# Ordering of the GpSimd pick-and-spread copies, and the SP loop's order of stores and W0 loads

A Trainium2 kernel in raw Bass, reviewed for correctness before it was run.

## The reference

~~~python
import numpy as np
import jax
import jax.numpy as jnp
def _softmax(x, axis=-1):
    return jax.nn.softmax(x, axis=axis)
def _gelu(x):
    return jax.nn.gelu(x, approximate=True)
def _silu(x):
    return jax.nn.silu(x)
def _sigmoid(x):
    return jax.nn.sigmoid(x)
def _layernorm(x, axis=-1, eps=1e-05):
    m = jnp.mean(x, axis=axis, keepdims=True)
    v = jnp.var(x, axis=axis, keepdims=True)
    return (x - m) / jnp.sqrt(v + eps)
def _scatter_add(tgt, idx, src, axis=0):
    return tgt.at[idx].add(src)
def _segment_sum(src, seg, n):
    return jax.ops.segment_sum(src, seg, n)
kernel_name = 'mk_cond_resid_d2_seqx_r2_c5e634'
def setup_inputs(seed: int=0):
    np.random.seed(seed)
    _w = jnp.asarray
    def _rec_inputs():
        import jax
        import jax.numpy as jnp
        _rk = jax.random.key(seed)
        x = -7.109e-05 + 0.9999 * jax.random.normal(jax.random.fold_in(_rk, 1), (128, 128, 1024), jnp.float32)
        _lenS = 128 - jax.random.randint(jax.random.fold_in(_rk, 7), (128,), 0, max(1, 128 // 4) + 1, jnp.int32)
        _lenS2 = 128 - jax.random.randint(jax.random.fold_in(_rk, 8), (128,), 0, max(1, 128 // 4) + 1, jnp.int32)
        itok_B_1_198 = jax.random.randint(jax.random.fold_in(_rk, 11), (128,), 1, 199, jnp.int32)
        itok_B_0_7 = jax.random.randint(jax.random.fold_in(_rk, 12), (128,), 0, 8, jnp.int32)
        fside_8xS_0 = -0.00162727 + 0.0609077 * jax.random.normal(jax.random.fold_in(_rk, 13), (8, 128), jnp.float32)
        return (x, itok_B_1_198, itok_B_0_7, fside_8xS_0)
    x, itok_B_1_198, itok_B_0_7, fside_8xS_0 = _rec_inputs()
    def _L0_cond_setup():
        import jax, jax.numpy as jnp
        import numpy as np
        B, C, T = (128, 128, 1024)
        S, D = (200, 128)
        key = jax.random.key(seed)
        k1, k2, k3 = jax.random.split(key, 3)
        x = jax.random.normal(k1, (B, C, T), dtype=jnp.float32)
        conditions = jax.random.randint(k2, (B,), 0, S, dtype=jnp.int64)
        weights = jax.random.normal(k3, (S, C, D), dtype=jnp.float32) / jnp.sqrt(jnp.float32(C))
        return {'x': x, 'conditions': conditions, 'weights': weights}
    _L0_cond_all = _L0_cond_setup()
    _L0_cond_in = {k: v for k, v in _L0_cond_all.items() if k in ('weights',)}
    del _L0_cond_all
    def _L1_cond_setup():
        import jax, jax.numpy as jnp
        import numpy as np
        B, C, T = (64, 128, 1024)
        D, N = (128, 8)
        key = jax.random.key(seed)
        k_x, k_s, k_w, k_b = jax.random.split(key, 4)
        scale = 1.0 / np.sqrt(C)
        x = jax.random.normal(k_x, (B, C, T), dtype=jnp.float32)
        subjects = jax.random.randint(k_s, (B,), 0, N, dtype=jnp.int64)
        weights = jax.random.normal(k_w, (N, C, D), dtype=jnp.float32) * scale
        bias = jax.random.normal(k_b, (N, D), dtype=jnp.float32) * scale
        return {'x': x, 'subjects': subjects, 'weights': weights, 'bias': bias}
    _L1_cond_all = _L1_cond_setup()
    _L1_cond_in = {k: v for k, v in _L1_cond_all.items() if k in ('weights',)}
    del _L1_cond_all
    return {'x': x, 'itok_B_1_198': itok_B_1_198, 'itok_B_0_7': itok_B_0_7, 'fside_8xS_0': fside_8xS_0, 'L0_cond_weights': _L0_cond_in['weights'], 'L1_cond_weights': _L1_cond_in['weights']}
def reference(x, itok_B_1_198, itok_B_0_7, fside_8xS_0, L0_cond_weights, L1_cond_weights):
    import jax
    import jax.numpy as jnp
    def _L0_cond_ref(x, conditions, weights):
        import jax, jax.numpy as jnp
        import numpy as np
        B, C, T = (128, 128, 1024)
        S, D = (200, 128)
        w = weights[conditions]
        return jnp.einsum('bct,bcd->bdt', x, w)
    def _L1_cond_ref(x, subjects, weights, bias):
        import jax, jax.numpy as jnp
        import numpy as np
        B, C, T = (64, 128, 1024)
        D, N = (128, 8)
        w = weights[subjects]
        b = bias[subjects]
        out = jnp.einsum('bct,bcd->bdt', x, w)
        out = out + b[:, :, None]
        return out
    x = x + _L0_cond_ref(x, itok_B_1_198, L0_cond_weights)
    x = x + _L1_cond_ref(x, itok_B_0_7, L1_cond_weights, fside_8xS_0)
    return x
_drawn_inputs = setup_inputs
def setup_inputs(seed=0):
    import zlib
    import numpy as np
    out = dict(_drawn_inputs(seed))
    spreads = {}
    factors = {}
    for name, (base, spread) in spreads.items():
        noise = np.random.default_rng([zlib.crc32(name.encode()), seed]).standard_normal(out[name].shape)
        drawn = base * np.exp(spread * noise) if base else spread * noise
        out[name] = jnp.asarray(drawn.astype(out[name].dtype))
    for name, factor in factors.items():
        out[name] = (out[name] * factor).astype(out[name].dtype)
    return out
~~~

## The kernel before

This version failed with a data race:

~~~text
RaceCondition: Serialization hazard (Pool instruction with Q7 core 2 reading SBUF partitions 32-47 then Pool instruction with Q7 core 0 reading SBUF partitions 32-47): the earlier instruction is Pool instruction #10 and engine Pool is only synchronized with Pool instructions through #8 when the current instruction issues; two Q7 cores both reading, or both writing, the same 16 SBUF partitions at the same time can corrupt data and hang the Pool engine (seen on trn2 hardware). Make the Pool engine wait for the earlier instruction's completion before it issues the current one.
Earlier instruction:
I-965 :  PL TensorCopy out=[dt.float32@j_pick_set+129:[[2064, 128], [1, 129]]] in=[dt.float32@j_all_set:R[Pool_tmp_970][[1032, 128], [1, 129]]] 
Current instruction:
I-977 :  PL TensorCopy out=[dt.float32@w0_home_set:R[Pool_tmp_982][[16384, 32], [1, 256]]] in=[dt.float32@w0_land_set+131072:[[4096, 32], [256, 2], [1, 128]]]  update:S[w0_spread]++1
~~~

~~~python
from contextlib import ExitStack
import concourse.bass as bass
from concourse import mybir
F32 = mybir.dt.float32
I32 = mybir.dt.int32
ALU = mybir.AluOpType
ACT = mybir.ActivationFunctionType
def conditioned_residual_kernel(nc, x, cond, w0_t, w1_bias, out):
    NQ, C, QB, T = x.shape
    B = NQ * QB
    N0, ROWS, _ = w0_t.shape
    C = x.shape[1]
    D = C
    KQ = 32
    KH = C // ROWS
    LAND = slice(KQ, KQ + ROWS)
    N1 = w1_bias.shape[1]
    assert C == 128 and ROWS == 2 * KQ and KH == 2
    PAIR = 2
    RING = 8
    QUAD = QB // PAIR
    QUADS = RING // QUAD
    PAIRS = B // PAIR
    ROUNDS = PAIRS // RING
    LAST = RING - 1
    ROUND_B = RING * PAIR
    HALF = T // 2
    MB = 2
    YB = 2
    AHEAD = QUADS - 1
    BY_PAIR = 2
    Y_FREE = ROUND_B // YB
    assert QUADS == 4 and QUAD == 2 and PAIRS % RING == 0 and HALF <= 512 and RING % MB == 0 and ROUND_B % YB == 0 and YB == PAIR
    with ExitStack() as ctx:
        def sb(name, shape, dt=F32):
            return ctx.enter_context(nc.sbuf_tensor(name, shape, dt))
        def sem(name):
            return ctx.enter_context(nc.semaphore(name))
        xy = sb("xy", [C, RING, PAIR, T])
        w0_land = sb("w0_land", [C, RING, PAIR, KH, D])
        w0_home = sb("w0_home", [C, B, D])
        w0_pick = sb("w0_pick", [C, RING, PAIR, D])
        j_all = sb("j_all", [C, N1, D + 1])
        j_pick = sb("j_pick", [C, RING, PAIR, D + 1])
        m_sb = sb("m_sb", [C, RING, PAIR, D])
        eye = sb("eye", [C, D])
        need_words = sb("need_words", [1, B], I32)
        cond_words = sb("cond_words", [1, 2, B], I32)
        home_words = sb("home_words", [1, B], I32)
        cond0_row = sb("cond0_row", [1, B])
        cond0_col = sb("cond0_col", [B, 1])
        ones = sb("ones", [1, B])
        batch_less_b = sb("batch_less_b", [B, B])
        same = sb("same", [B, B])
        same_batch = sb("same_batch", [B, B])
        home_less_b = sb("home_less_b", [B, 1])
        y_ps = ctx.enter_context(nc.psum_tensor("y_ps", [D, YB, 2, HALF], F32))
        m_ps = ctx.enter_context(nc.psum_tensor("m_ps", [C, MB, 512], F32))
        home_ps = ctx.enter_context(nc.psum_tensor("home_ps", [1, 512], F32))
        cond0_ps = ctx.enter_context(nc.psum_tensor("cond0_ps", [B, 512], F32))
        cond_loaded = sem("cond_loaded")
        ones_ready = sem("ones_ready")
        cond0_row_ready = sem("cond0_row_ready")
        cond0_spread = sem("cond0_spread")
        batch_counted = sem("batch_counted")
        home_step = sem("home_step")
        home_turned = sem("home_turned")
        home_ready = sem("home_ready")
        w1_loaded = sem("w1_loaded")
        x_loaded = [sem(f"x_loaded{q}") for q in range(QUADS)]
        w0_loaded = [sem(f"w0_loaded{s}") for s in range(RING)]
        last_pair_loaded = sem("last_pair_loaded")
        stored = [sem(f"stored{q}") for q in range(QUADS)]
        eye_cleared = sem("eye_cleared")
        eye_ready = sem("eye_ready")
        j_ready = sem("j_ready")
        w0_spread = sem("w0_spread")
        picked = sem("picked")
        product_ready = sem("product_ready")
        m_ready = [sem(f"m_ready{s}") for s in range(MB)]
        y_ready = sem("y_ready")
        left_out = [sem(f"left_out{s}") for s in range(YB)]
        right_out = [sem(f"right_out{s}") for s in range(YB)]
        def half(h):
            return slice(h * HALF, (h + 1) * HALF)
        def slots(q):
            return xy[:, q * QUAD:(q + 1) * QUAD, :, :].rearrange("c s k t -> c (s k t)")
        def quad_of(t, r, q):
            return t[bass.ds(r * QUADS + q, 1), :, :, :].rearrange("n c k t -> (n c) (k t)")
        def pair_of(t, n, s):
            return t[n, :, (s % QUAD) * PAIR:(s % QUAD + 1) * PAIR, :].rearrange("c k t -> c (k t)")
        def stored_once(r, q):
            return r * 16 + (16 if q < BY_PAIR else 0)
        def x_loaded_once(r, q):
            return r * 16 + (32 if q == 0 else 16)
        def y_free(r, b):
            return r * (ROUND_B // YB) + Y_FREE + b // YB
        def y_out(r, b):
            return y_free(r, b) + 1
        def m_made(r, s):
            return r * (RING // MB) + s // MB + 1
        def pick_free(r, s):
            return r * (ROUND_B // YB) + s + 1
        block = ctx.enter_context(nc.Block())
        @block.sync
        def _(sp):
            def words_of(words, last, why):
                return nc.values_load_multi_w_load_instructions(
                    words, engines=(mybir.EngineType.SP,), min_val=0, max_val=last,
                    skip_runtime_bounds_check_because=why)[1]
            def index_words(b):
                return words_of(cond_words[0:1, 0, b], N0 - 1,
                                "the reference indexes a table of N0 rows with each of these cond words")
            def load_one(s, k, i, needed):
                sp.dma_start(w0_land[LAND, s, k, :, :].rearrange("p h c -> p (h c)"),
                             w0_t[bass.ds(i, 1), :, :].rearrange("n p f -> (n p) f"),
                             cond=needed).then_inc(w0_loaded[s], 16)
            def load_w0_first(q, x_between=None):
                i_of = index_words(slice(q * QB, (q + 1) * QB))
                for k in range(QB):
                    if k == PAIR and x_between:
                        x_between()
                    load_one(q * QUAD + k // PAIR, k % PAIR, i_of[k], None)
            def load_w0(r, s, pairs=1):
                sp.wait_ge(picked, r * RING + (s + pairs - RING))
                for n in range(s, s + pairs):
                    sp.wait_ge(w0_loaded[n], r * (PAIR * 16))
                b = r * ROUND_B + s * PAIR
                i_of = index_words(bass.ds(b, pairs * PAIR))
                needed = words_of(need_words[0:1, bass.ds(b, pairs * PAIR)], 1,
                                  "each word of need is the 0 or 1 of a comparison")
                for k in range(pairs * PAIR):
                    load_one(s + k // PAIR, k % PAIR, i_of[k], needed[k])
            def load_quad(r, q):
                sp.dma_start(slots(q), quad_of(x, r, q)).then_inc(x_loaded[q], 16)
            def load_pair(n, s, loaded):
                sp.dma_start(xy[:, s, :, :].rearrange("c k t -> c (k t)"), pair_of(x, n, s)).then_inc(loaded, 16)
            def wait_out(r, s):
                for k in range(PAIR):
                    b = s * PAIR + k
                    sp.wait_ge(left_out[b % YB], y_out(r, b))
                    sp.wait_ge(right_out[b % YB], y_out(r, b))
            def store_quad(r, q):
                wait_out(r, q * QUAD + QUAD - 1)
                sp.dma_start(quad_of(out, r, q), slots(q)).then_inc(stored[q], 16)
            def store_pair(r, s):
                wait_out(r, s)
                sp.dma_start(pair_of(out, r * QUADS + s // QUAD, s), xy[:, s, :, :].rearrange("c k t -> c (k t)"))\
                  .then_inc(stored[s // QUAD], 16)
            def load_quad_again(r, q):
                sp.wait_ge(stored[q], stored_once(r, q))
                load_quad(r, q)
            def load_w0_of(r, q):
                load_w0(r, q * QUAD, QUAD)
            sp.dma_start(j_all[:].rearrange("c n d -> c (n d)"), w1_bias.rearrange("c n d -> c (n d)"))\
              .then_inc(w1_loaded, 16)
            load_pair(0, 0, x_loaded[0])
            sp.wait_ge(cond_loaded, 16)
            load_w0_first(0, lambda: load_pair(0, 1, x_loaded[0]))
            for q in range(1, QUADS):
                load_quad(0, q)
                load_w0_first(q)
            sp.wait_ge(home_ready, 2)
            load_w0(1, 0)
            store_pair(0, 0)
            load_w0(1, 1)
            store_pair(0, 1)
            load_w0(1, 2)
            store_pair(0, 2)
            store_pair(0, 3)
            load_quad_again(1, 0)
            load_w0(1, 3)
            store_quad(0, 2)
            load_quad_again(1, 1)
            load_w0_of(1, 2)
            store_quad(0, 3)
            load_quad_again(1, 2)
            load_w0_of(1, 3)
            with sp.Fori(1, ROUNDS - 1) as r:
                for q in range(QUADS - 1, 2 * QUADS - 1):
                    now = (r + q // QUADS, q % QUADS)
                    after = (r + (q + 1) // QUADS, (q + 1) % QUADS)
                    load_w0_of(*after)
                    store_quad(r + (q - AHEAD) // QUADS, (q - AHEAD) % QUADS)
                    load_quad_again(*now)
            store_quad(ROUNDS - 1, 0)
            sp.wait_ge(stored[QUADS - 1], stored_once(ROUNDS - 1, QUADS - 1))
            load_pair(NQ - 1, LAST - 1, x_loaded[QUADS - 1])
            load_pair(NQ - 1, LAST, last_pair_loaded)
            for q in range(1, QUADS - 1):
                store_quad(ROUNDS - 1, q)
            store_pair(ROUNDS - 1, LAST - 1)
            for k in range(PAIR):
                b = LAST * PAIR + k
                sp.wait_ge(left_out[b % YB], y_out(ROUNDS - 1, b))
                sp.wait_ge(right_out[b % YB], y_out(ROUNDS - 1, b))
                sp.dma_start(out[NQ - 1, :, QB - PAIR + k, :], xy[:, LAST, k, :]).then_inc(stored[QUADS - 1], 16)
            for q in range(QUADS - 1):
                sp.wait_ge(stored[q], stored_once(ROUNDS, q))
            sp.wait_ge(stored[QUADS - 1], stored_once(ROUNDS, QUADS - 1) + 32)
        @block.gpsimd
        def _(pool):
            def words_of(words, last, why):
                return nc.values_load_multi_w_load_instructions(
                    words, engines=(mybir.EngineType.Pool,), min_val=0, max_val=last,
                    skip_runtime_bounds_check_because=why)[1]
            def pick_quad(r, q):
                b = bass.ds(r * ROUND_B + q * QB, QB)
                j_of = words_of(cond_words[0:1, 1, b], N1 - 1,
                                "the reference indexes a table of N1 rows with each of these cond words")
                home_of = words_of(home_words[0:1, b], B - 1,
                                   "a home is the number of the first batch with the same w0, so it is below B")
                pool.wait_ge(left_out[YB - 1], pick_free(r, q * QUAD + QUAD - 1))
                pool.wait_ge(right_out[YB - 1], pick_free(r, q * QUAD + QUAD - 1))
                for p in range(QUAD):
                    s = q * QUAD + p
                    for k in range(PAIR):
                        nc.gpsimd.tensor_copy(
                            j_pick[:, s, k, :],
                            j_all[:, bass.ds(j_of[p * PAIR + k], 1), :].rearrange("c n d -> c (n d)"))
                    pool.wait_ge(w0_loaded[s], r * (PAIR * 16) + PAIR * 16)
                    for g in range(ROWS // KQ):
                        for h in range(KH):
                            k_of = slice((g * KH + h) * KQ, (g * KH + h + 1) * KQ)
                            nc.gpsimd.tensor_copy(
                                w0_home[k_of, bass.ds(r * ROUND_B + s * PAIR, PAIR), :],
                                w0_land[KQ + g * KQ:KQ + (g + 1) * KQ, s, :, h, :]).then_inc(w0_spread, 1)
                    pool.wait_ge(w0_spread, r * (RING * C // KQ) + (s + 1) * (C // KQ))
                    for k in range(PAIR):
                        last = nc.gpsimd.tensor_copy(
                            w0_pick[:, s, k, :],
                            w0_home[:, bass.ds(home_of[p * PAIR + k], 1), :].rearrange("k b c -> k (b c)"))
                    last.then_inc(picked, 1)
            nc.gpsimd.memset(eye[:], 0.0).then_inc(eye_cleared, 1)
            pool.wait_ge(eye_cleared, 1)
            nc.gpsimd.affine_select(out=eye[:], in_=eye[:], compare_op=ALU.not_equal, fill=1.0, base=0,
                                    pattern=[[-1, D]], channel_multiplier=1).then_inc(eye_ready, 1)
            nc.gpsimd.iota(batch_less_b[:], pattern=[[1, B]], base=-B, channel_multiplier=0,
                           allow_small_or_imprecise_dtypes=True).then_inc(batch_counted, 1)
            pool.wait_ge(cond_loaded, 16)
            pool.wait_ge(j_ready, 1)
            pool.wait_ge(home_ready, 2)
            with pool.Fori(0, ROUNDS) as r:
                for q in range(QUADS):
                    pick_quad(r, q)
        @block.tensor
        def _(pe):
            def product(r, s):
                pe.wait_ge(picked, r * RING + (s + 1))
                for k in range(PAIR):
                    last = nc.tensor.matmul(m_ps[:, s % MB, k * D:(k + 1) * D], w0_pick[:, s, k, :],
                                            j_pick[:, s, k, 0:D], start=True, stop=True)
                last.then_inc(product_ready, 1)
            def results(r, s, k):
                b = s * PAIR + k
                if k == 0:
                    if s % QUAD == 0:
                        pe.wait_ge(x_loaded[s // QUAD], x_loaded_once(r, s // QUAD))
                    if s == LAST:
                        pe.wait_ge(last_pair_loaded, r * 16 + 16)
                    pe.wait_ge(m_ready[s % MB], m_made(r, s))
                for h in range(2):
                    pe.wait_ge((left_out, right_out)[h][b % YB], y_free(r, b))
                    nc.tensor.matmul(y_ps[:, b % YB, h, :], m_sb[:, s, k, :], xy[:, s, k, half(h)],
                                     start=True, stop=True).then_inc(y_ready, 1)
            pe.wait_ge(ones_ready, 1)
            pe.wait_ge(cond0_row_ready, 1)
            nc.tensor.matmul(cond0_ps[:, 0:B], ones[:], cond0_row[:], start=True, stop=True)
            nc.tensor.matmul(cond0_ps[:, B:B + 1], cond0_row[:], ones[0:1, 0:1], start=True, stop=True)\
              .then_inc(cond0_spread, 1)
            pe.wait_ge(eye_ready, 1)
            pe.wait_ge(home_step, 4)
            nc.tensor.matmul(home_ps[0:1, 0:B], home_less_b[:], eye[:], start=True, stop=True)\
              .then_inc(home_turned, 1)
            with pe.Fori(0, ROUNDS) as r:
                product(r, 0)
                for s in range(RING):
                    results(r, s, 0)
                    if s < LAST:
                        product(r, s + 1)
                    results(r, s, 1)
        @block.vector
        def _(dve):
            nc.vector.memset(ones[:], 1.0).then_inc(ones_ready, 1)
            for n in range(YB):
                nc.vector.sem_inc(left_out[n], Y_FREE)
                nc.vector.sem_inc(right_out[n], Y_FREE)
            nc.vector.sem_inc(last_pair_loaded, (ROUNDS - 1) * 16)
            dve.wait_ge(cond_loaded, 16)
            nc.vector.tensor_copy(cond0_row[:], cond_words[:, 0, :]).then_inc(cond0_row_ready, 1)
            dve.wait_ge(cond0_spread, 1)
            nc.vector.tensor_copy(cond0_col[:], cond0_ps[:, B:B + 1]).then_inc(home_step, 1)
            dve.wait_ge(home_step, 1)
            nc.vector.tensor_scalar(same[:], cond0_ps[:, 0:B], cond0_col[:], None, ALU.is_equal).then_inc(home_step, 1)
            dve.wait_ge(home_step, 2)
            dve.wait_ge(batch_counted, 1)
            nc.vector.tensor_tensor(same_batch[:], same[:], batch_less_b[:], ALU.mult).then_inc(home_step, 1)
            dve.wait_ge(home_step, 3)
            nc.vector.tensor_reduce(home_less_b[:], same_batch[:], mybir.AxisListType.X, ALU.min)\
              .then_inc(home_step, 1)
            dve.wait_ge(w1_loaded, 16)
            dve.wait_ge(eye_ready, 1)
            nc.vector.tensor_tensor(j_all[:, :, 0:D], j_all[:, :, 0:D],
                                    eye[:].rearrange("c (o d) -> c o d", o=1).to_broadcast([C, N1, D]), ALU.add)\
              .then_inc(j_ready, 1)
            dve.wait_ge(home_turned, 1)
            nc.vector.tensor_tensor(need_words[:], home_ps[0:1, 0:B], batch_less_b[0:1, :], ALU.is_equal)\
              .then_inc(home_ready, 1)
            nc.vector.tensor_scalar(home_words[:], home_ps[0:1, 0:B], float(B), None, ALU.add)\
              .then_inc(home_ready, 1)
            def sum_m(r, s):
                dve.wait_ge(picked, r * RING + (s + 1))
                dve.wait_ge(product_ready, r * RING + (s + 1))
                nc.vector.tensor_tensor(m_sb[:, s, :, :],
                                        m_ps[:, s % MB, 0:PAIR * D].rearrange("c (k d) -> c k d", k=PAIR),
                                        j_pick[:, s, :, 0:D], ALU.add).then_inc(m_ready[s % MB], 1)
            def left(r, s, k):
                b = s * PAIR + k
                dve.wait_ge(y_ready, r * (2 * ROUND_B) + (2 * b + 1))
                nc.vector.tensor_scalar(xy[:, s, k, half(0)], y_ps[:, b % YB, 0, :], j_pick[:, s, k, D:D + 1], None,
                                        ALU.add).then_inc(left_out[b % YB], 1)
            with dve.Fori(0, ROUNDS) as r:
                sum_m(r, 0)
                for s in range(RING):
                    left(r, s, 0)
                    if s < LAST:
                        sum_m(r, s + 1)
                    left(r, s, 1)
        @block.scalar
        def _(act):
            def right(r, s, k):
                b = s * PAIR + k
                if k == 0:
                    act.wait_ge(picked, r * RING + (s + 1))
                act.wait_ge(y_ready, r * (2 * ROUND_B) + (2 * b + 2))
                nc.scalar.activation(xy[:, s, k, half(1)], y_ps[:, b % YB, 1, :], ACT.Identity,
                                     bias=j_pick[:, s, k, D:D + 1]).then_inc(right_out[b % YB], 1)
            act.dma_start(cond_words[:].rearrange("o f b -> o (f b)"), cond).then_inc(cond_loaded, 16)
            with act.Fori(0, ROUNDS) as r:
                for s in range(RING):
                    for k in range(PAIR):
                        right(r, s, k)
def kernel(x, itok_B_1_198, itok_B_0_7, fside_8xS_0, L0_cond_weights, L1_cond_weights):
    import numpy as np
    import concourse.bacc as bacc
    from concourse.bass_utils import run_bass_kernel_spmd
    nc = bacc.Bacc("TRN2", target_bir_lowering=False, num_devices=1)
    x = np.asarray(x)
    B, C, T = x.shape
    QB = 4
    x_quads = np.ascontiguousarray(x.reshape(B // QB, QB, C, T).transpose(0, 2, 1, 3))
    arrays = {
        "x": x_quads,
        "cond": np.concatenate([np.asarray(itok_B_1_198), np.asarray(itok_B_0_7)]).reshape(1, -1),
        "w0_t": np.ascontiguousarray(np.asarray(L0_cond_weights).transpose(0, 2, 1).reshape(-1, 2, 2, 32, C)
                                     .transpose(0, 1, 3, 2, 4)).reshape(-1, 64, 2 * C),
        "w1_bias": np.concatenate([np.asarray(L1_cond_weights).transpose(1, 0, 2),
                                   np.asarray(fside_8xS_0).T[:, :, None]], axis=2),
    }
    aps = [nc.dram_tensor(name, a.shape, mybir.dt.from_np(a.dtype), kind="ExternalInput").ap()
           for name, a in arrays.items()]
    out = nc.dram_tensor("out", x_quads.shape, mybir.dt.from_np(x.dtype), kind="ExternalOutput").ap()
    conditioned_residual_kernel(nc, *aps, out)
    result = run_bass_kernel_spmd(nc, [arrays], core_ids=[0])
    return np.ascontiguousarray(result.results[0]["out"].transpose(0, 2, 1, 3)).reshape(B, C, T)
~~~

## The change

The kernel computes (I+W0)(I+W1) per batch, applies it to x and adds a bias, streaming x through a ring of eight pairs. This version makes GpSimd wait on a new semaphore `j_picked` after the `j_pick` copies, so that the 32-partition spread copies start only when every Q7 core has finished the 128-partition copies. In the SP steady loop the store of a quad now comes before the W0 load into the same quad's landing slots, so the store's waits also protect those slots and the explicit wait on `picked` is dropped there. The prologue keeps that wait through `load_w0_next`.

~~~diff
--- before.py
+++ after.py
@@ -73,8 +73,9 @@
         stored = [sem(f"stored{q}") for q in range(QUADS)]
         eye_cleared = sem("eye_cleared")
         eye_ready = sem("eye_ready")
         j_ready = sem("j_ready")
+        j_picked = sem("j_picked")
         w0_spread = sem("w0_spread")
         picked = sem("picked")
         product_ready = sem("product_ready")
         m_ready = [sem(f"m_ready{s}") for s in range(MB)]
@@ -121,17 +122,19 @@
                     if k == PAIR and x_between:
                         x_between()
                     load_one(q * QUAD + k // PAIR, k % PAIR, i_of[k], None)
             def load_w0(r, s, pairs=1):
-                sp.wait_ge(picked, r * RING + (s + pairs - RING))
                 for n in range(s, s + pairs):
                     sp.wait_ge(w0_loaded[n], r * (PAIR * 16))
                 b = r * ROUND_B + s * PAIR
                 i_of = index_words(bass.ds(b, pairs * PAIR))
                 needed = words_of(need_words[0:1, bass.ds(b, pairs * PAIR)], 1,
                                   "each word of need is the 0 or 1 of a comparison")
                 for k in range(pairs * PAIR):
                     load_one(s + k // PAIR, k % PAIR, i_of[k], needed[k])
+            def load_w0_next(s, pairs=1):
+                sp.wait_ge(picked, s + pairs)
+                load_w0(1, s, pairs)
             def load_quad(r, q):
                 sp.dma_start(slots(q), quad_of(x, r, q)).then_inc(x_loaded[q], 16)
             def load_pair(n, s, loaded):
                 sp.dma_start(xy[:, s, :, :].rearrange("c k t -> c (k t)"), pair_of(x, n, s)).then_inc(loaded, 16)
@@ -160,29 +163,29 @@
             for q in range(1, QUADS):
                 load_quad(0, q)
                 load_w0_first(q)
             sp.wait_ge(home_ready, 2)
-            load_w0(1, 0)
+            load_w0_next(0)
             store_pair(0, 0)
-            load_w0(1, 1)
+            load_w0_next(1)
             store_pair(0, 1)
-            load_w0(1, 2)
+            load_w0_next(2)
             store_pair(0, 2)
             store_pair(0, 3)
             load_quad_again(1, 0)
-            load_w0(1, 3)
+            load_w0_next(3)
             store_quad(0, 2)
             load_quad_again(1, 1)
-            load_w0_of(1, 2)
+            load_w0_next(4, QUAD)
             store_quad(0, 3)
             load_quad_again(1, 2)
-            load_w0_of(1, 3)
+            load_w0_next(6, QUAD)
             with sp.Fori(1, ROUNDS - 1) as r:
                 for q in range(QUADS - 1, 2 * QUADS - 1):
                     now = (r + q // QUADS, q % QUADS)
                     after = (r + (q + 1) // QUADS, (q + 1) % QUADS)
+                    store_quad(r + (q - AHEAD) // QUADS, (q - AHEAD) % QUADS)
                     load_w0_of(*after)
-                    store_quad(r + (q - AHEAD) // QUADS, (q - AHEAD) % QUADS)
                     load_quad_again(*now)
             store_quad(ROUNDS - 1, 0)
             sp.wait_ge(stored[QUADS - 1], stored_once(ROUNDS - 1, QUADS - 1))
             load_pair(NQ - 1, LAST - 1, x_loaded[QUADS - 1])
@@ -214,11 +217,13 @@
                 pool.wait_ge(right_out[YB - 1], pick_free(r, q * QUAD + QUAD - 1))
                 for p in range(QUAD):
                     s = q * QUAD + p
                     for k in range(PAIR):
-                        nc.gpsimd.tensor_copy(
+                        last = nc.gpsimd.tensor_copy(
                             j_pick[:, s, k, :],
                             j_all[:, bass.ds(j_of[p * PAIR + k], 1), :].rearrange("c n d -> c (n d)"))
+                    last.then_inc(j_picked, 1)
+                    pool.wait_ge(j_picked, r * RING + (s + 1))
                     pool.wait_ge(w0_loaded[s], r * (PAIR * 16) + PAIR * 16)
                     for g in range(ROWS // KQ):
                         for h in range(KH):
                             k_of = slice((g * KH + h) * KQ, (g * KH + h + 1) * KQ)
~~~

## The check

The check is the build for the chip, then a run in the instruction-level simulator with its race detector on. The run must end, and the outputs must be finite and agree with the reference within bounds. The ways it can end:

A. it passes
B. a data race: two accesses to the same memory (SBUF, PSUM or DRAM) that nothing orders, a PSUM bank conflict among them
C. a semaphore race: a wait that different increments can meet, or an increment or clear that is not ordered with a wait and can change what the wait sees
D. deadlock or hang: instructions wait on each other for ever, whether the build finds the cycle, the simulator stops, or the run times out
E. NaN or inf turns up in an output or on the way
F. wrong values: finite, but they differ from the reference by more than the check allows
G. a read of memory that was never written or still holds another tile's data, or an access out of bounds
H. the build refuses the kernel: no space, an operand or instruction that the hardware rules do not allow, or a check of the builder such as low-precision accumulation
I. the chip stops the program with an error

## The review, before the run

**GpSimd cores.** The reported pair was a 128-partition `j_pick` copy (core 2 reads 32-47) followed by the first spread copy (core 0 reads 32-47). Now `last.then_inc(j_picked, 1)` sits on the second `j_pick` copy, and `pool.wait_ge(j_picked, r * RING + (s + 1))` precedes the spread. There is one increment per pair and eight per round, so the wait asks for exactly the increment just issued. The previous pair's `w0_pick` copies come earlier on the same queue, so the wait covers them too.

**The four spread copies among themselves.** No wait separates them. Copies 1 and 2 both read partitions 32-63, and write 0-31 and 32-63. Copies 3 and 4 both read 64-95, and write 64-95 and 96-127.
- If cores followed output partitions, copy 1 (core 0) and copy 2 (core 2) would both read 32-47 unordered, which is the same hazard again.
- The tool message says core 0 reads 32-47, so cores do not follow input partitions.
- The Trainium skill's "GPSIMD Engine Reference" gives only cores 0 and 1 reach into all four quadrants. Under output numbering, copy 4 would need core 6 to read 64-79, which it cannot reach.
- Counting cores from the operand's start is the consistent reading. Every 32-partition copy then runs on cores 0 and 1, in program order.

This place deserves the least trust, since the earlier run stopped before copy 2.

**Spread to pick.** `w0_spread` gets 4 per pair and 32 per round. The wait is `r * 32 + (s + 1) * 4`, so all four writes land before the 128-partition reads of `w0_home`. Going from `w0_pick` to the next `j_pick`, both use the same core for the same partitions.

**`w0_land` reuse without `picked`.** In the loop, `store_quad(r, 0)` precedes `load_w0_of(r+1, 0)`, and likewise for quads 1, 2 and 3.
- For quad 0, `wait_out(r, 1)` asks for `left_out` of 8r+10, which is the initial 8 plus 8r+2 pairs.
- DVE reaches that only after `sum_m(r, 1)` has waited for `picked` of 8r+2.
- GpSimd raises that after its `w0_spread` wait, so both slots' landing reads are complete.
- Write after write is held by `w0_loaded[n] >= r * 32`.

In the prologue, `load_w0_next` waits for `s + pairs`, which equals the old expression at r = 1. The calls (4, QUAD) and (6, QUAD) match the old quads 2 and 3.

**Deadlock.** `store_quad(r, q)` needs pairs through 2q+1 of round r, plus the next pair's product, because PE issues `product(r, s+1)` before `results(r, s, 1)`. All W0 of round r was loaded in the previous trip or the prologue. x of (r, 3) is loaded after `store_quad(r, 0)` and is needed only from pair 6. `store_quad(r, 3)` needs nothing of round r+1, because pair 7 issues no further product. GpSimd's `pick_free` needs the same slot of the previous round only.

**Counts.** There are 8 rounds and the loop runs r = 1 to 6. `stored[3]` ends at 7·16 + 48 = 160, which is what the last wait asks. `last_pair_loaded` starts at 112 and reaches 128. The x loads reach 32 + 16r for quad 0 and 16 + 16r for the others. A `w0_loaded` wait always asks for both DMAs of a pair.

**PSUM.** 4 + 2 + 1 + 1 banks are used. DVE and ACT read different banks of `y_ps`. `m_ps` is rewritten only after the `m_ready` wait that follows `sum_m` of its last user.

**Values.** The host layout puts row d = 64g + 32h + k at partition 32 + 32g + k, column block h. The spread writes it to partition (2g+h)·32 + k, which matches. Duplicate batches may copy stale landing data into `w0_home`, but `home_words` names only first occurrences. Round 0 loads every landing slot unconditionally, so nothing unwritten is read. Skipped conditional DMAs must still raise `w0_loaded`; this diff does not alter that mechanism.

**Space.** About 177 KiB per partition is used and one semaphore is added, roughly 40 in all.

Chances: A 0.82, B 0.09, C 0.01, D 0.03, E 0.01, F 0.02, G 0.01, H 0.01, I 0.00.

Forecast: A.

## The result

The version passed the check. It also gave the right result on a Trainium2 chip.

## Why

**GpSimd copies of different widths.** The earlier run failed between the second `j_pick` copy (`j_pick_set+129`, instruction #10) and the first spread copy. Core 2 was reading partitions 32-47 in the first, and core 0 read the same partitions in the second. Pool was synchronised only through #8.

Now `last.then_inc(j_picked, 1)` sits on that second copy, and `pool.wait_ge(j_picked, r * RING + (s + 1))` stands before the spread. There is one increment per pair and eight per round, so the wait needs exactly the increment just issued. Each core works through its queue in order. The second copy being complete on all cores therefore also covers the first copy and the preceding pair's `w0_pick` copies.

Two small slips would bring the hazard back (neither run). Waiting for `r * RING + s` would be met by earlier pairs. Putting the increment on the `k = 0` copy would leave #10 uncovered.

**The four spread copies.** No wait separates them, and copies 1 and 2 both read partitions 32-63. If copy 2 ran on cores 2 and 3, core 2 would read 32-47 beside core 0, and the rule that stopped the earlier run should fire again. It did not fire. That fits both copies running on the same cores, which keep program order.

**Spread to pick.** The 128-partition `w0_pick` copies read rows that other cores wrote. `w0_spread` gains four per pair, and its wait asks for `r * 32 + (s + 1) * 4`, so all four copies have completed.

**Landing slots in the SP loop.** The wait on `picked` is gone from `load_w0`. Its place is taken by order: `store_quad` of (r, j) now precedes `load_w0_of` of (r+1, j), for j = 0 to 3.
- The store waits for `left_out` of 8r + 8 + s + 1 with s = 2j + 1. The first 8 are the initial credit.
- DVE reaches that count only after `sum_m(r, s)`, which waits for `picked` of 8r + s + 1.
- GpSimd raises `picked` after its `w0_spread` wait, so the reads of `w0_land` for both slots are over.

With the old order and no `picked` wait, the latest waits ahead of the load for quad 0 would be those on round r-1's results and stores and on `w0_loaded`. None of them covers round r's reads of the slot, so that would be a race (not run). In the prologue the loads for slots 0 to 2 still come before the stores of those slots, and `load_w0_next` keeps the wait as `s + pairs`, the old expression at r = 1.

**No deadlock from the move.** In SP's code the store now stands before the load. It waits on DVE and ACT, whose results need PE, and PE issues `product(r, s + 1)` first. That product needs W0 of round r, loaded in the previous trip or the prologue. For the last quad s + 1 does not exist, because of `if s < LAST`. So no store waits for a load that stands behind it.

**What is not settled.** Both edits arrived together and the earlier run stopped at its first hazard, so no run tests the SP order apart from `j_picked`. The core numbering of narrow copies is inferred from one message and one pass.

## On a chip

A simulator pass leaves open whether silicon assigns the Q7 cores to 32-partition copies as the race detector does, and whether chip timing exposes an order that the detector does not model. That consecutive Pool instructions do not hold the cores together on silicon rests on the Trainium skill's "GPSIMD Engine Reference". The correct chip result shows the values came out right there, but does not by itself prove the order.

## The review in hindsight

The forecast was right. Two steps decided it: matching the `j_picked` count to its wait, and following `left_out` back through `sum_m` to `picked` and `w0_spread`, which showed that the moved store replaces the dropped wait.

One supporting argument was weak. The review wrote "Under output numbering, copy 4 would need core 6 to read 64-79, which it cannot reach". It took that from the table of extended addressing. The same page says the table does not matter for ordinary elementwise work, where only the engine FIFO path counts, so it was no firm ground for ruling out output numbering for a `tensor_copy`. The tool message could not either: the first spread copy writes from partition 0, so core 0 fits output numbering as well as numbering from the start.

The pass now speaks for the review's conclusion. Before the run, that point was open, and the review did call it the place that deserves the least trust.

## What to carry to other kernels

On GpSimd, look at every place where consecutive instructions change partition range or width, because a different Q7 core may then touch the same 16 partitions. Make the engine wait for the earlier instructions' completion; if one increment stands for all, put it on the last of them, as on the second `j_pick` copy here.
When a wait is removed because another wait now comes first, follow the chain from the remaining wait back to the last read of the buffer, with counts. Then check separately the prologue, where the order may differ.
